# A change to a kernel

A Trainium2 kernel in raw Bass. Each change is traced through the code before it is run; then its result is given, and at the end why.

## The inputs

From the reference program:

~~~python
kernel_name = 'mk_gnn_preln_d4_gnn_r16_1c521f'
~~~

The reference program's inputs, by name, type and shape:

~~~text
x: float32 [3125, 256]
src: int32 [103125]
dst: int32 [103125]
edge_attr_18: float32 [103125, 18]
edge_attr_64: float32 [103125, 64]
edge_type_8: int32 [103125]
edge_weight: float32 [103125]
L0_gnn_Wqkv: float32 [256, 512]
L0_gnn_bqkv: float32 [512]
L0_gnn_Wk_rpe: float32 [18, 128]
L0_gnn_bk_rpe: float32 [128]
L0_gnn_Wq_rpe: float32 [18, 128]
L0_gnn_bq_rpe: float32 [128]
L1_gnn_Wq: float32 [256, 256]
L1_gnn_bq: float32 [256]
L1_gnn_Wk: float32 [256, 256]
L1_gnn_bk: float32 [256]
L1_gnn_Wv: float32 [256, 256]
L1_gnn_bv: float32 [256]
L1_gnn_We: float32 [64, 32]
L1_gnn_be: float32 [32]
L1_gnn_Wo: float32 [256, 256]
L1_gnn_bo: float32 [256]
L1_gnn_ln1_g: float32 [256]
L1_gnn_ln1_b: float32 [256]
L1_gnn_ln2_g: float32 [256]
L1_gnn_ln2_b: float32 [256]
L1_gnn_W1: float32 [256, 1024]
L1_gnn_b1: float32 [1024]
L1_gnn_W2: float32 [1024, 256]
L1_gnn_b2: float32 [256]
L1_gnn_alpha: float32 [1]
L1_gnn_beta: float32 [1]
L2_gnn_weight: float32 [8, 256, 256]
L2_gnn_gamma: float32 [256]
L2_gnn_beta: float32 [256]
L3_gnn_W: float32 [256, 256]
L3_gnn_attn_l: float32 [4, 64]
L3_gnn_attn_r: float32 [4, 64]
L3_gnn_bias: float32 [256]
~~~

## The kernel

This version passes the check below. Parts that the changes do not touch are left out, as marked.

~~~python
from contextlib import ExitStack, contextmanager
import concourse.bass as bass
from concourse import mybir
F32 = mybir.dt.float32
BF16 = mybir.dt.bfloat16
I32 = mybir.dt.int32
ALU = mybir.AluOpType
ACT = mybir.ActivationFunctionType
AX_X = mybir.AxisListType.X
P = 128
N, DIM, E = 3125, 256, 103125
BN = P - 2
# ... lines 13 to 15 left out
G = 8
DUOS = G // 2
TI = 808
ISTEPS = TI // G
# ... lines 20 to 55 left out
            def sbuf(name, shape, dt=F32):
                return ctx.enter_context(nc.sbuf_tensor(f"{label}_{name}", shape, dt))
            @staticmethod
            def sem(name):
                s = nc.alloc_semaphore(f"{label}_{name}")
                sems.append(s)
                return s
# ... lines 63 to 70 left out
def repeated(eng, count):
    return range(count)
def build_constants(pool, C, made):
# ... lines 74 to 80 left out
    link(pool.iota(C.iota_i[:], pattern=[[1, P]], base=0, channel_multiplier=0))
    marks["iota"] = link(pool.tensor_copy(C.iota[:], C.iota_i[:]))
# ... lines 83 to 101 left out
    link(pool.tensor_copy(C.iota_b[:], C.iota[:]))
    for odd in range(2):
        link(pool.tensor_copy(C.columns[:, odd, :], C.iota[:]))
    for i in range(2):
        link(pool.memset(C.columns[:, 1, BN + i:BN + i + 1], float(BN + 1 - i)))
    link(pool.iota(C.iota_i[:, 0:1], pattern=[[0, 1]], base=0, channel_multiplier=-1))
# ... lines 108 to 111 left out
def make_digits(eng, K, lo_i, hi_i, done, link):
# ... lines 113 to 115 left out
    eng.tensor_copy(K.hi_b[:], hi_i[:])
    link(eng.tensor_copy(K.lo_b[:], lo_i[:]))
def make_codes(eng, K, lo_i, hi_i, done, link):
    eng.tensor_scalar(K.seg[:], K.key[:], 1.0, None, ALU.add)
    link(eng.scalar_tensor_tensor(out=lo_i[:], in0=hi_i[:], scalar=float(P), in1=lo_i[:], op0=ALU.mult, op1=ALU.add))
    link(eng.tensor_scalar(lo_i[:], lo_i[:], float(127 * P), float(1 << 16), ALU.add, ALU.mult))
    eng.tensor_copy(K.code, lo_i[:].bitcast(F32)).then_inc(done, 1)
def load_heads(sp, O, landed):
    seg_word = O.rec[0:EP].rearrange("(t q) w -> q t w", q=P)[:, :, O.words["seg"]]
    whole = (TB - 1) * P
    sp.dma_start(O.seg_head[:, 0:TB - 1], seg_word[0, 0:whole].rearrange("(k p) -> p k", p=P)).then_inc(landed, 16)
    sp.dma_start(O.seg_head[0:TLAST, TB - 1:TB], seg_word[0, whole:T].rearrange("(t o) -> t o", o=1)).then_inc(landed, 16)
    sp.dma_start(O.seg_prev[1:P, 0:1], seg_word[P - 1, 0:P - 1].rearrange("(t o) -> t o", o=1)).then_inc(landed, 16)
    sp.dma_start(O.seg_prev[:, 1:TB - 1], seg_word[P - 1, P - 1:whole - 1].rearrange("(k p) -> p k", p=P)).then_inc(landed, 16)
    sp.dma_start(O.seg_prev[0:TLAST, TB - 1:TB], seg_word[P - 1, whole - 1:T - 1].rearrange("(t o) -> t o", o=1)).then_inc(landed, 16)
def store_conts(sp, O, stored):
    sp.dma_start(O.conts.rearrange("(k p) -> p k", p=P), O.cont_key[:]).then_inc(stored, 16)
def load_conts(sp, O, landed):
    sp.dma_start(O.cont_all[:], O.conts.rearrange("(o t) -> o t", o=1).to_broadcast([P, TB * P])).then_inc(landed, 16)
def make_conts(dve, O, step):
    dve.tensor_tensor(O.seg_prev[:], O.seg_prev[:], O.seg_head[:], ALU.is_equal).then_inc(step, 1)
    dve.wait_ge(step, 1)
    dve.tensor_tensor(O.cont_key[:], O.seg_prev[:], O.seg_head[:], ALU.mult).then_inc(step, 1)
class EdgeKeys:
    def __init__(self, order, key, other):
        self.order, self.key, self.other = order, key, other
def sort_all(nc, C, A, x, by_src, by_dst, projected, kv0, q0, acc0, w_attr, attr_weights):
    ps = C.psum
    ROUND = 4
    ROUNDS = ISTEPS // ROUND
    LAYOUT, SPARE, TABLE = 7, 1, 6
    FILLS = 22
    PAIRS_OF_ROUNDS = ISTEPS // (2 * ROUND)
    LAST_ROUND = ISTEPS - PAIRS_OF_ROUNDS * 2 * ROUND
    H = projected.shape[1]
    FA = A["edge_attr_64"].shape[1]
    HALF = G // 2
    KV = kv0.shape[1]
    QW = q0.shape[2]
    QSCALE = 8 ** -0.5
    def at(j, b):
        return lambda k, o: j * (ROUND * k) + (b * k + o)
    def turn_of(j, b):
        return j * (ROUND // 2) + b // 2
    def opening(j, b, n):
        return isinstance(j, int) and j * ROUND + b < n
    def steps(eng, body):
        for j in repeated(eng, ROUNDS):
            for b in range(ROUND):
                body(j, b, (j, b + 1) if b + 1 < ROUND else (j + 1, 0), False)
        body(ROUNDS, 0, None, True)
    def fill_blank(eng, order, part, parts):
        each = -(-STEPS // parts)
        first, end = part * each, min(part * each + each, STEPS)
        eng.dma_start(order.rec[0:EP].rearrange("(s p c) w -> p s (c w)", p=P, c=G)[:, first:end],
                      order.blank[:].rearrange("p c w -> p (c w)").unsqueeze(1).to_broadcast([P, end - first, G * order.width])
                      ).then_inc(order.blanked, 16)
    def rows_main(dram):
        return dram[0:MAIN * P, :].rearrange("(p j) a -> p j a", j=MAIN)
    def rows_rest(dram):
        return dram[MAIN * P:MAIN * P + RCOL * P, :].rearrange("(g p) a -> p g a", p=P)
    with phase(nc, "sort") as ph:
        src_i, dst_i, type_i = (ph.sbuf(name, [P, TI], I32) for name in ("src_i", "dst_i", "type_i"))
        weight = ph.sbuf("weight", [P, TI])
        rel_i = ph.sbuf("rel_i", [P, TI], I32)
# ... lines 181 to 186 stand in the diff
            K.code = codes[:, i, :]
            K.hi_b, K.lo_b = ph.sbuf(f"{name}_hi", [P, TI], BF16), ph.sbuf(f"{name}_lo", [P, TI], BF16)
            K.seg = ph.sbuf(f"{name}_seg", [P, TI])
            K.rec = ph.sbuf(f"{name}_rec", [P, ROUND, G, K.order.width])
            K.pos_i = ph.sbuf(f"{name}_pos_i", [P, ROUND, G], I32)
        hot_hi = ph.sbuf("hot_hi", [P, 2, HALF, P, 2], BF16)
        hot_lo = ph.sbuf("hot_lo", [P, 2, HALF, P, 2], BF16)
        hot_hi_t = ph.sbuf("hot_hi_t", [P, 2, G, P])
        hist = ph.sbuf("hist", [NB, P])
        cum = ph.sbuf("cum", [NB, P])
        full_i = ph.sbuf("full_i", [NB, 2], I32)
        room = ph.sbuf("room", [NB, 1])
        before_row = ph.sbuf("before_row", [NB, 1])
        end_row = ph.sbuf("end_row", [NB, 1])
        duo_i = ph.sbuf("duo_i", [NB, T // 2], I32)
        duo_f = ph.sbuf("duo_f", [NB, T // 2])
        behind = ph.sbuf("behind", [NB, T // 2])
        duo_at = ph.sbuf("duo_at", [1, T // 2])
        duo_hi = ph.sbuf("duo_hi", [1, STEPS])
        duo_lo = ph.sbuf("duo_lo", [1, STEPS])
        starts = ph.sbuf("starts", [NB, P])
        table = ph.sbuf("table", [P, 2, P])
        junk = ph.sbuf("junk", [P, G, 3 * P], BF16)
        earlier = ph.sbuf("earlier", [P, 2, P], BF16)
        base = ph.sbuf("base", [P, 2, G])
        rank = ph.sbuf("rank", [P, 2, G])
        key_cur = ph.sbuf("key_cur", [P, 2, G])
        code_cur = ph.sbuf("code_cur", [P, 2, G], BF16)
        next_hi = ph.sbuf("next_hi", [P, 2, HALF, NB, 2], BF16)
        next_lo = ph.sbuf("next_lo", [P, 2, HALF, P, 2], BF16)
        space = acc0[:].rearrange("p b w -> p (b w)").bitcast(BF16)
        of_hi, of_lo = 2 * ROUND * HALF * NB * 2, 2 * ROUND * HALF * P * 2
        round_hi = space[:, 0:of_hi].rearrange("p (r b m n i) -> p r b m n i", r=2, b=ROUND, m=HALF, n=NB)
        round_lo = space[:, of_hi:of_hi + of_lo].rearrange("p (r b m n i) -> p r b m n i", r=2, b=ROUND, m=HALF, n=P)
        iota_twice = ph.sbuf("iota_twice", [P, P, 2], BF16)
        feat = ph.sbuf("feat", [P, ROUND, G, FA])
        feat_t = ph.sbuf("feat_t", [P, 2, HALF, P])
        feat_out = ph.sbuf("feat_out", [P, 2, G, H])
        duo_w = ph.sbuf("duo_w", [P, 2 * H])
        stats = ph.sbuf("stats", [P, 6])
        moments = ph.sbuf("moments", [P, 2])
        root = ph.sbuf("root", [P, 3])
        shift = ph.sbuf("shift", [P, 1])
        cur = ph.sbuf("cur", [P, DIM])
        cur_t = ph.sbuf("cur_t", [P, 2, P])
        qkv_w = ph.sbuf("qkv_w", [P, 2, QW + KV])
        qkv_b = ph.sbuf("qkv_b", [P, QW + KV])
        kv_row = ph.sbuf("kv_row", [P, KV])
        loads = [(src_i, A["src"]), (dst_i, A["dst"]), (type_i, A["edge_type_8"]), (weight, A["edge_weight"])]
        PARTS = 3
        padded = ph.sem("padded")
        made = ph.sem("made")
        duo_made = ph.sem("duo_made")
        duo_cleared = ph.sem("duo_cleared")
        attr_cleared = ph.sem("attr_cleared")
        x_cleared = ph.sem("x_cleared")
        set_up = ph.sem("set_up")
        x_in = ph.sem("x_in")
        duo_in = ph.sem("duo_in")
        attr_in = ph.sem("attr_in")
        loaded = [ph.sem(f"loaded{k}") for k in range(4)]
        weights_in = ph.sem("weights_in")
        dve_step = ph.sem("dve_step")
        pool_step = ph.sem("pool_step")
        coded = [ph.sem(f"coded{k}") for k in range(2)]
        rel_made = ph.sem("rel_made")
        dve_made, pool_made = [0], [0]
        def link(dve, ins):
            dve_made[0] += 1
            ins.then_inc(dve_step, 1)
            dve.wait_ge(dve_step, dve_made[0])
        def pool_link(pool, ins):
            pool_made[0] += 1
            ins.then_inc(pool_step, 1)
# ... lines 261 to 266 stand in the diff
        feat_turned = ph.sem("feat_turned")
        feat_taken = ph.sem("feat_taken")
        feat_made = ph.sem("feat_made")
        feat_staged = ph.sem("feat_staged")
        feat_stored = [ph.sem(f"feat_stored{b}") for b in range(2)]
        feat_dram = A["edge_attr_64"]
# ... lines 273 to 278 stand in the diff
        def lay_out(dve, counts, done):
            dve.wait_ge(sums, 4 * done + 1)
            link(dve, dve.tensor_copy(hist[:], counts))
            link(dve, dve.tensor_tensor_scan(cum[:], C.ones[0:NB, :], hist[:], 0.0, ALU.mult, ALU.add))
            link(dve, dve.tensor_scalar(full_i[:, 0:1], cum[:, P - 1:P], float(DUO - 1), None, ALU.add))
            link(dve, dve.tensor_scalar(full_i[:, 1:2], full_i[:, 0:1], 8, None, ALU.arith_shift_right))
            dve.tensor_scalar(room[:], full_i[:, 1:2], float(DUO), None, ALU.mult).then_inc(starts_ready, 1)
            dve.wait_ge(starts_ready, 3 * done + 1)
            dve.wait_ge(sums, 4 * done + 2)
            link(dve, dve.tensor_copy(before_row[:], ps[0:NB, LAYOUT, 500:501]))
            dve.scalar_tensor_tensor(out=starts[:], in0=cum[:], scalar=before_row[:], in1=hist[:],
                                     op0=ALU.add, op1=ALU.subtract).then_inc(starts_ready, 1)
            link(dve, dve.tensor_tensor(end_row[:], before_row[:], room[:], ALU.add))
            dve.tensor_scalar(behind[:], duo_f[:], end_row[:], None, ALU.is_ge).then_inc(starts_ready, 1)
        def lay_out_blocks(dve, O, done):
            dve.wait_ge(sums, 4 * done + 4)
            dve.tensor_scalar(O.has_edges[:], ps[:, LAYOUT, 440:440 + NB], 0.0, None, ALU.is_gt)
            link(dve, dve.tensor_scalar(duo_at[:], ps[0:1, LAYOUT, 0:T // 2], float(NB - 1), None, ALU.min))
            duo = duo_at[:].rearrange("o (s m) -> o m s", m=PAIRS)
            link(dve, dve.scalar_tensor_tensor(out=duo_hi[:], in0=duo[:, 3], scalar=32.0, in1=duo[:, 2], op0=ALU.mult, op1=ALU.add))
            link(dve, dve.scalar_tensor_tensor(out=duo_lo[:], in0=duo[:, 1], scalar=32.0, in1=duo[:, 0], op0=ALU.mult, op1=ALU.add))
            dve.scalar_tensor_tensor(out=O.duo_block[:], in0=duo_hi[:], scalar=1024.0, in1=duo_lo[:], op0=ALU.mult, op1=ALU.add)
        def rows_before(pe, done):
            pe.wait_ge(starts_ready, 3 * done + 1)
            pe.matmul(ps[0:NB, LAYOUT, 500:501], C.upper[0:NB, 0:NB], room[:], start=True, stop=True).then_inc(sums, 1)
        def block_sums(pe, done):
            pe.wait_ge(starts_ready, 3 * done + 3)
            pe.transpose(ps[:, LAYOUT, 440:440 + NB], hist[:], C.ident[0:NB, 0:NB]).then_inc(sums, 1)
            pe.matmul(ps[0:1, LAYOUT, 0:T // 2], C.ones[0:NB, 0:1], behind[:], start=True, stop=True).then_inc(sums, 1)
        marks = {}
        class Opening:
            @staticmethod
            def gpsimd(pool):
                for (tile, _), pad in zip(loads, (N, N, 0, 0.0)):
                    pool.memset(tile[:, MAIN + RCOL:TI], pad).then_inc(padded, 1)
                marks.update(build_constants(pool, C, made))
                pool.iota(duo_i[:], pattern=[[DUO, T // 2]], base=0, channel_multiplier=0).then_inc(duo_made, 1)
                pool.memset(duo_w[:], 0.0).then_inc(duo_cleared, 1)
                pool.memset(w_attr[:], 0.0).then_inc(attr_cleared, 1)
                pool.wait_ge(attr_cleared, 1)
                pool.memset(x[96:P], 0.0).then_inc(x_cleared, 1)
                pool.wait_ge(x_cleared, 1)
                pool.memset(x[:, NB - 1, :], 0.0).then_inc(x_cleared, 1)
                pool.memset(hot_hi_t[:], 0.0)
                pool.memset(hot_hi[:], 0.0)
                pool.memset(table[:], 0.0)
                for K in keys_of:
# ... lines 326 to 338 stand in the diff
                    sp.wait_ge(padded, k + 1)
                    sp.dma_start(tile[:, 0:MAIN], dram[0:MAIN * P].rearrange("(p j) -> p j", j=MAIN)).then_inc(loaded[k], 16)
                    with nc.allow_non_contiguous_dma(reason="the last columns hold neighbouring edges in neighbouring partitions"):
                        sp.dma_start(tile[:, MAIN:MAIN + RCOL], dram[MAIN * P:MAIN * P + RCOL * P].rearrange("(g p) -> p g", p=P)
                                     ).then_inc(loaded[k], 16)
                    sp.dma_start(tile[0:RLAST, MAIN + RCOL:MAIN + RCOL + 1],
                                 dram[E - RLAST:E].rearrange("(p o) -> p o", o=1)).then_inc(loaded[k], 16)
                sp.wait_ge(duo_cleared, 1)
                for c in range(2):
                    sp.dma_start(duo_w[c * FA:c * FA + FA, c * H:c * H + H], A["L1_gnn_We"]).then_inc(duo_in, 16)
                sp.wait_ge(attr_cleared, 1)
                for c in range(G // 2):
                    for i, (w, bias) in enumerate(attr_weights):
                        r0 = c * by_src.width
                        cols = slice(i * QW, i * QW + QW)
                        sp.dma_start(w_attr[r0:r0 + by_src.attrs, c % 2, cols], w).then_inc(attr_in, 16)
                        r0 += by_src.words["one"]
                        sp.dma_start(w_attr[r0:r0 + 1, c % 2, cols], bias.rearrange("(o n) -> o n", o=1)).then_inc(attr_in, 16)
                full = (NB - 1) * BN
                sp.wait_ge(x_cleared, 2)
                sp.dma_start(x[0:BN, 0:NB - 1, :], A["x"][0:full].rearrange("(b p) w -> p b w", p=BN)).then_inc(x_in, 16)
                sp.dma_start(x[0:LAST, NB - 1, :], A["x"][full:N]).then_inc(x_in, 16)
                sp.dma_start(qkv_w[:], A["L0_gnn_Wqkv"].rearrange("(k p) n -> p k n", p=P)).then_inc(weights_in, 16)
                sp.dma_start(qkv_b[:], A["L0_gnn_bqkv"].rearrange("(o n) -> o n", o=1).to_broadcast([P, QW + KV])).then_inc(weights_in, 16)
                sp.wait_ge(set_up, 1)
            @staticmethod
            def vector(dve):
                dve.wait_ge(made, marks["iota"])
                dve.tensor_copy(iota_twice[:], bc(C.iota[:], 2))
                dve.memset(earlier[:, 0, :], 1.0)
                dve.wait_ge(made, marks["ones"])
# ... lines 370 to 378 stand in the diff
                            dve.wait_ge(hist_used, j * 2 + r - 1)
                        for b in range(ROUND):
                            ones(j, r, b)
                dve.wait_ge(hist_used, 2 * PAIRS_OF_ROUNDS - 1)
                for b in range(ROUND):
                    ones(PAIRS_OF_ROUNDS, 0, b)
                dve.wait_ge(hist_used, 2 * PAIRS_OF_ROUNDS)
                for b in range(LAST_ROUND - ROUND):
                    ones(PAIRS_OF_ROUNDS, 1, b)
                make_codes(dve, keys_of[0], lo_i, hi_i, coded[0], lambda ins: link(dve, ins))
                dve.wait_ge(duo_made, 1)
                dve.tensor_copy(duo_f[:], duo_i[:])
                dve.wait_ge(set_up, 1)
                one = by_src.words["one"]
                dve.memset(keys_of[0].rec[:, :, :, one:one + 1], 1.0).then_inc(rel_made, 1)
            @staticmethod
            def other_keys(dve):
                dve.wait_ge(loaded[1], 16 * PARTS)
                make_digits(dve, keys_of[1], lo_i, hi_i, coded[1], lambda ins: link(dve, ins))
                make_codes(dve, keys_of[1], lo_i, hi_i, coded[1], lambda ins: link(dve, ins))
                dve.wait_ge(loaded[2], 16 * PARTS)
                dve.scalar_tensor_tensor(out=rel_i[:], in0=src_i[:], scalar=8.0, in1=type_i[:], op0=ALU.mult, op1=ALU.add
                                         ).then_inc(rel_made, 1)
            @staticmethod
            def tensor(pe):
# ... lines 404 to 411 stand in the diff
                                             start=False, stop=False, skip_group_check=True)
# ... lines 413 to 421 stand in the diff
            O, A_, rec = K.order, K.order.attrs, K.rec
            reci = rec[:].bitcast(I32)
            name = O.label
            pos_i = K.pos_i
            hot_ready = ph.sem(f"{name}_hot_ready")
            seg_ready = ph.sem(f"{name}_seg_ready")
            words_ready = ph.sem(f"{name}_words_ready")
            attrs_in = [ph.sem(f"{name}_attrs_in{u}") for u in range(ROUND // 2)]
            turned = ph.sem(f"{name}_turned")
            turned_copied = ph.sem(f"{name}_turned_copied")
            keys_ready = ph.sem(f"{name}_keys_ready")
            ranked = ph.sem(f"{name}_ranked")
            table_ready = ph.sem(f"{name}_table_ready")
            looked_up = ph.sem(f"{name}_looked_up")
            row_used = [ph.sem(f"{name}_row_used{b}") for b in range(2)]
            table_moved = ph.sem(f"{name}_table_moved")
            pos_ready = ph.sem(f"{name}_pos_ready")
            scattered = [ph.sem(f"{name}_scattered{b}") for b in range(ROUND)]
            scatters_begun = ph.sem(f"{name}_scatters_begun")
            words_begun = ph.sem(f"{name}_words_begun")
            loads_begun = ph.sem(f"{name}_loads_begun")
            def sync(sp):
                beside.sync_start(sp)
                def body(j, b, ahead, tail):
                    if tail:
                        sp.wait_ge(scattered[b], j * P)
                        sp.dma_start(rec[:, b, 0:RCOL, 0:A_], rows_rest(attr_dram)).then_inc(attrs_in[0], 16)
                        sp.dma_start(rec[0:RLAST, b, RCOL, 0:A_], attr_dram[E - RLAST:E, :]).then_inc(attrs_in[0], 16)
                    elif b % 2 == 0:
                        sp.wait_ge(scattered[b], j * P)
                        sp.sem_inc(loads_begun, 1)
                        sp.wait_ge(scattered[b + 1], j * P)
                        sp.dma_start(rec[:, b:b + 2, :, 0:A_],
                                     rows_main(attr_dram)[:, bass.ds(at(j, b)(G, 0), 2 * G), :].rearrange("p (s c) a -> p s c a", s=2)
                                     ).then_inc(attrs_in[b // 2], 16)
                    beside.sync(sp, j, b, tail)
                steps(sp, body)
                beside.sync_end(sp)
            def gpsimd(pool):
                pool.wait_ge(O.blanked, 16 * beside.fills)
                def body(j, b, ahead, tail):
                    pool.wait_ge(words_ready, at(j, b)(1, 1))
                    pool.wait_ge(attrs_in[b // 2], j * 16 + (32 if tail else 16))
                    for d in range(PAIRS):
                        pool.wait_ge(pos_ready, at(j, b)(PAIRS, d + 1))
                        pool.sem_inc(scatters_begun, 1)
                        for c in (2 * d, 2 * d + 1):
                            pool.indirect_dma_start(O.rec, bass.IndirectOffsetOnAxis(ap=pos_i[:, b, c:c + 1], axis=0),
                                                    rec[:, b, c, :], None).then_inc(scattered[b], 16)
                steps(pool, body)
            def scalar(act):
                beside.scalar_start(act)
                if prior:
                    act.wait_ge(prior.ranked, 2 * ISTEPS)
                    act.wait_ge(prior.looked_up, G * ISTEPS)
                act.wait_ge(coded[done], 1)
                act.wait_ge(rel_made, done + 1)
                def keys(j, b):
                    u, cols = b % 2, bass.ds(at(j, b)(G, 0), G)
                    act.copy(key_cur[:, u, :], K.code[:, cols])
                    act.copy(code_cur[:, u, :], K.code[:, cols]).then_inc(seg_ready, 1)
                def turn(j, b, h):
                    act.wait_ge(turned, at(j, b)(2, h + 1))
                    act.copy(hot_hi_t[0:NB, b % 2, 4 * h:4 * h + 4, :], ps[0:NB, 0, :].rearrange("k (c e) -> k c e", c=4)
                             ).then_inc(turned_copied, 1)
                def record_words(j, b):
                    cols = bass.ds(at(j, b)(G, 0), G)
                    act.wait_ge(scattered[b], j * P)
                    act.sem_inc(words_begun, 1)
                    for w, src, whole in words:
                        last = act.copy((reci if whole else rec)[:, b, :, O.words[w]], src[:, cols])
# ... lines 493 to 497 left out
                act.copy(table[0:NB, 0, :], starts[:]).then_inc(table_ready, 1)
                record_words(0, 0)
                def body(j, b, ahead, tail):
                    n = at(j, b)
                    for d in range(PAIRS):
                        act.wait_ge(table_moved, n(PAIRS, d + 1))
                        act.wait_ge(looked_up, n(G, 2 * d))
                        act.copy(table[0:NB, (d + 1) % 2, :], ps[0:NB, TABLE, 0:P]).then_inc(table_ready, 1)
# ... lines 506 to 516 left out
            def vector(dve):
                def one_hots(j, b):
                    position_ones(dve, K, hot_hi[:, b % 2, :, 0:NB, :], hot_lo[:, b % 2], bass.ds(at(j, b)(G, 0), G), hot_ready)
# ... lines 520 to 529 left out
                def body(j, b, ahead, tail):
                    n, u = at(j, b), b % 2
                    for h in range(2):
                        dve.wait_ge(keys_ready, n(2, h + 1))
                        for c in range(4 * h, 4 * h + 4):
                            first, mates = (0, P) if c % 2 else (1, 0)
                            end = P * (c % 4) + P
                            last = dve.scalar_tensor_tensor(out=junk[:, c, 0:P + mates].rearrange("p (t e) -> p t e", e=P),
# ... lines 538 to 541 left out
                        for c in range(4 * h, 4 * h + 4):
                            dve.wait_ge(looked_up, n(G, c + 1))
                            dve.scalar_tensor_tensor(out=junk[:, c, 2 * P:3 * P], in0=ps[:, 2 + c % 2, 0:P], scalar=1.0,
# ... lines 545 to 556 left out
            def tensor(pe):
# ... lines 558 to 577 left out
                if prior:
                    pe.wait_ge(prior.ranked, 2 * ISTEPS)
# ... lines 580 to 608 left out
                pe.wait_ge(table_ready, PAIRS * ISTEPS + 1)
# ... lines 610 to 615 left out
        def all_scattered(eng, done_pass):
            for b in range(ROUND):
# ... lines 618 to 620 left out
        class FirstPass:
# ... lines 622 to 629 left out
            def sync(sp, j, b, tail):
                if not opening(j, b, ROUND):
                    sp.wait_ge(feat_turned, at(j, b)(1, 1) - ROUND)
# ... lines 633 to 641 left out
            def vector(dve, j, b, tail):
# ... lines 643 to 645 left out
                position_ones(dve, keys_of[1], next_hi[:, u], next_lo[:, u], bass.ds(at(j, b)(G, 0), G), next_ready)
# ... lines 647 to 653 left out
            def count(pe, u, tiles):
                for c in tiles:
                    last = pe.matmul(ps[0:NB, TABLE, P:2 * P], next_hi[:, u, c // 2, :, c % 2], next_lo[:, u, c // 2, :, c % 2],
                                     start=False, stop=False, skip_group_check=True)
                return last
            @classmethod
            def tensor_count(cls, pe, j, b):
# ... lines 661 to 663 left out
                cls.count(pe, (b + 1) % 2, range(G)).then_inc(next_used, 1)
            @staticmethod
            def multiply(pe, j, b):
                pe.wait_ge(feat_taken, at(j, b)(1, 1))
                for i in range(HALF):
# ... lines 669 to 671 left out
            def tensor(cls, pe, j, b, d, tail):
                if d == 0 and not opening(j, b, 1):
                    cls.multiply(pe, *((j, b - 1) if b else (j - 1, ROUND - 1)))
                if d == 2:
# ... lines 676 to 680 left out
                    for i in range(HALF):
# ... lines 682 to 685 left out
            def tensor_end(cls, pe):
                cls.multiply(pe, ROUNDS, 0)
                pe.wait_ge(next_ready, 2 * ISTEPS)
                cls.count(pe, (ISTEPS + 1) % 2, range(G))
# ... lines 690 to 692 left out
            def scalar_start(act):
                act.wait_ge(set_up, 1)
# ... lines 695 to 697 left out
            def stage(act, j, b):
                act.wait_ge(feat_made, at(j, b)(1, 1))
                act.wait_ge(feat_stored[b % 2], turn_of(j, b) * 16)
                act.copy(feat_out[:, b % 2], ps[:, SPARE, 0:HALF * 2 * H].rearrange("p (c w) -> p c w", c=G)).then_inc(feat_staged, 1)
            @classmethod
            def scalar(cls, act, j, b, d, tail):
                last = None if opening(j, b, 1) else ((j, b - 1) if b else (j - 1, ROUND - 1))
# ... lines 705 to 719 left out
                if d == 3:
                    act.wait_ge(feat_turned, at(j, b)(1, 1))
                    act.copy(feat_t[:, b % 2], ps[:, SPARE, :].rearrange("p (i e) -> p i e", i=HALF)).then_inc(feat_taken, 1)
            @classmethod
            def scalar_end(cls, act):
                cls.stage(act, ROUNDS, 0)
                act.wait_ge(feat_staged, ISTEPS)
# ... lines 727 to 743 left out
        class SecondPass:
            fills = FILLS
            @staticmethod
            def sync_start(sp):
                sp.wait_ge(feat_stored[0], (ISTEPS // 2 + 2) * 16)
                sp.wait_ge(feat_stored[1], ISTEPS // 2 * 16)
# ... lines 750 to 757 left out
            def store(sp, j):
                sp.wait_ge(qkv_staged, j * 2 + 2)
                sp.sem_inc(stores_begun, 1)
                sp.dma_start(kv0[bass.ds(j * BN, BN), :], kv_row[0:BN, :]).then_inc(kv_stored, 16)
            @classmethod
            def sync(cls, sp, j, b, tail):
                if b == 1 and not opening(j, b, ROUND):
# ... lines 765 to 783 left out
            def vector(dve, j, b, tail):
# ... lines 785 to 791 left out
                if b == 0:
# ... lines 793 to 795 left out
                    dve.sem_inc(moments_begun, 1)
# ... lines 797 to 815 left out
            def tensor_start(pe):
                pe.wait_ge(feat_staged, ISTEPS)
# ... lines 818 to 842 left out
            def scalar(act, j, b, d, tail):
# ... lines 844 to 848 left out
                if b == 1 and d == 3:
                    act.wait_ge(shift_ready, j * 2 + 2)
                    act.activation(cur[:], x[:, bass.ds(j, 1), :].rearrange("p o w -> p (o w)"), ACT.Relu,
                                   bias=shift[:], scale=root[:, 2:3]).then_inc(cur_ready, 1)
                if b == 2 and d == 1:
                    act.wait_ge(cur_turned, j + 1)
                    act.copy(cur_t[:], ps[:, SPARE, 0:2 * P].rearrange("p (k e) -> p k e", k=2)).then_inc(cur_copied, 1)
# ... lines 856 to 858 left out
        first = scatter(keys_of[0], A["edge_attr_18"], [("seg", keys_of[0].seg, False), ("lo", keys_of[0].lo_b, False), ("idx", dst_i, True)],
                        FirstPass, ps[0:NB, LAYOUT, 0:P], 0, None)
        second = scatter(keys_of[1], projected, [("seg", keys_of[1].seg, False), ("lo", keys_of[1].lo_b, False), ("idx", src_i, True),
# ... lines 862 to 892 left out
def make_constants(nc, ctx):
    def sb(name, shape, dt=F32):
        return ctx.enter_context(nc.sbuf_tensor(name, shape, dt))
    C = Consts()
    C.psum = ctx.enter_context(nc.psum_tensor("banks", [P, 8, 512], F32))
    C.ident, C.ident_b = sb("ident", [P, P]), sb("ident_b", [P, P], BF16)
    C.lower, C.upper = sb("lower", [P, P]), sb("upper", [P, P])
    C.ones, C.to_next = sb("ones", [P, P]), sb("to_next", [P, P])
    C.zeros_b = sb("zeros_b", [P, P], BF16)
    C.iota, C.iota_i, C.iota_b = sb("iota", [P, P]), sb("iota_i", [P, P], I32), sb("iota_b", [P, P], BF16)
    C.columns, C.minus_p = sb("columns", [P, 2, P]), sb("minus_p", [P, 1])
    C.far_blank = sb("far_blank", [P, DIM + 2 * MOST_HEADS])
    C.far_blanked = nc.alloc_semaphore("far_blanked")
# ... lines 906 to 922 left out
def edge_layer(nc, C, L, label, tab, q, acc, w_attr=None, beside=None):
# ... lines 924 to 930 left out
    QW = L.q_width
# ... lines 932 to 974 left out
    with phase(nc, label) as ph:
# ... lines 976 to 980 left out
        apart = ph.sbuf("apart", [P, G, P], BF16)
        off = ph.sbuf("off", [P, G, P], BF16)
        lo_b = ph.sbuf("lo_b", [P, G], BF16)
# ... lines 984 to 1041 left out
        with ph.block() as block:
# ... lines 1043 to 1067 left out
            def _(pool):
                def body(j, b):
                    r = b % BUFS
                    pool.wait_ge(rec_in[b // LOAD], j * 16 + 16)
                    for c in range(G):
                        if c % 4 == 0:
                            if not first_steps(j, b, BUFS):
                                pool.wait_ge(summed, at(j, b)(PAIRS, c // 2 + 2) - BUFS * PAIRS)
                            pool.sem_inc(gathers_begun, 1)
# ... lines 1077 to 1081 left out
            def _(pe):
                if kind == 3:
                    pe.wait_ge(parts_ready, 5)
                def spread_lo(j, b, h):
# ... lines 1086 to 1092 left out
                    for c in range(4):
                        last = pe.matmul(ps[:, LO_BANKS[h], P * c:P * c + P], lo_b[:, 4 * h + c:4 * h + c + 1].to_broadcast([P, P]),
# ... lines 1095 to 1163 left out
                def turn_scores(j, b):
# ... lines 1165 to 1173 left out
                    pe.sem_inc(turns_begun, 1)
                    bank, c0 = SCORE_AT
                    pe.transpose(ps[0:HG, bank, c0:c0 + P], score[:].rearrange("p g h -> p (g h)"), C.ident[:]).then_inc(score_turned, 1)
                def turn_back(j, b):
# ... lines 1178 to 1187 left out
                    pe.sem_inc(turns_begun, 1)
# ... lines 1189 to 1304 left out
            def _(act):
                ends_rows = C.ends[0:T, 0:OW].rearrange("(i q) w -> q i w", q=2)
                def columns(j, b):
                    act.wait_ge(rec_in[b // LOAD], j * 16 + 16)
                    act.copy(lo_b[:], rec[:, b, :, lo])
                    act.copy(seg_wide[:], rec[:, b, :, seg:seg + 1].to_broadcast([P, G, H])).then_inc(cols_ready, 1)
                def part(j, b, h):
                    act.wait_ge(lo_rows, at(j, b)(2, h + 1))
                    act.activation(apart[:, 4 * h:4 * h + 4, :], ps[:, LO_BANKS[h], :].rearrange("p (c e) -> p c e", c=4), ACT.Abs,
                                   bias=C.minus_p[:]).then_inc(lo_apart, 1)
                def hot_rows(j, b, h):
# ... lines 1316 to 1319 left out
                    act.activation(hot_t[:, b % 2, 4 * h:4 * h + 4, :], apart[:, 4 * h:4 * h + 4, :], ACT.Relu, bias=1.0, scale=-1.0
                                   ).then_inc(hot_t_ready, 1)
                def front(j, b):
                    n = at(j, b)
                    act.wait_ge(front_turned, n(1, 1))
                    if kind == 0:
                        if not first_steps(j, b, 2):
                            act.wait_ge(at_edges, n(DU, 0) - DU)
                        act.copy(attr_t[:, b % 2], ps[0:K, 0, 0:2 * P].rearrange("k (h e) -> k h e", h=2)).then_inc(attrs_copied, 1)
# ... lines 1329 to 1338 left out
                def one_hot(j, b, between=None):
                    n = at(j, b)
                    act.wait_ge(placed, n(2, 2))
                    for c in range(G):
                        last = act.activation(off[:, c, :], C.columns[:, c % 2, :], ACT.Abs, bias=column[:, b % 2, c:c + 1], scale=-1.0)
# ... lines 1344 to 1349 left out
                    act.activation(hot[:, b % 2], off[:], ACT.Relu, bias=1.0, scale=-1.0).then_inc(hot_ready, 1)
# ... lines 1351 to 1353 left out
                def tails(j, b):
                    act.wait_ge(exp_turned, at(j, b)(1, 1))
                    if kind == 0:
                        r = b % BUFS
                        act.copy(kv[:, r, :, koff + DIM:koff + MW], ps[:, 0, EXP_AT:EXP_AT + HG].rearrange("p (c h) -> p c h", c=G))
                        act.copy(kv[:, r, :, koff + MW:koff + OW], ps[:, 7, OW:OW + HG].rearrange("p (c h) -> p c h", c=G)
                                 ).then_inc(tail_copied, 1)
                        return
                    act.copy(kv[:, b % BUFS, :, koff + DIM:koff + OW].rearrange("p c (i h) -> p i c h", i=2),
                             ps[:, 0, 2 * P:2 * P + 2 * HG].rearrange("p (i c h) -> p i c h", i=2, c=G)).then_inc(tail_copied, 1)
                def move_sums(j, b, pairs):
# ... lines 1365 to 1368 left out
                    for m in pairs:
                        act.wait_ge(summed, n(PAIRS, m + 1))
                        if kind == 1:
                            act.copy(acc[:, bass.ds(blocks[m], 1), :].rearrange("p o w -> p (o w)"), ps[:, 6 + m % 2, 0:OW]
                                     ).then_inc(acc_kept, 1)
                            act.copy(pair_sums[ENDS:P, b % HELD, m, :], ps[ENDS:P, 6 + m % 2, 0:OW]).then_inc(sums_copied, 1)
                            continue
                        if not first_steps(j, b, 1):
                            act.wait_ge(added, n(PAIRS, m) - (PAIRS - 1))
                        act.copy(pair_sums[:, b % HELD, m, :], ps[:, 6 + m % 2, 0:OW]).then_inc(sums_copied, 1)
# ... lines 1379 to 1595 left out
def relation_sums(nc, C, O, label, tab, acc):
# ... lines 1597 to 1621 left out
    with phase(nc, label) as ph:
# ... lines 1623 to 1633 left out
        with ph.block() as block:
# ... lines 1635 to 1647 left out
            def _(pool):
                def body(j, b, ahead):
# ... lines 1650 to 1653 left out
                    pool.sem_inc(gathers_begun, 1)
# ... lines 1655 to 1675 left out
            def _(dve):
                dve.tensor_copy(ps[:, IOTA, 0:P], C.iota[:]).then_inc(cleared, 1)
# ... lines 1678 to 1709 left out
    first, end = PARTS[part]
# ... lines 1711 to 1767 left out
def move_parts(act, C, L, S):
    for k in range(TB):
        act.wait_ge(S.conts_summed, k + 1)
        act.copy(S.sums[:, k, 0:L.msg_width], C.psum[:, FAR_BANKS[k % len(FAR_BANKS)], 0:L.msg_width]).then_inc(S.sums_ready, 1)
# ... lines 1772 to 1776 left out
        pool.indirect_dma_start(S.far_dram, bass.IndirectOffsetOnAxis(ap=S.row_i[:, k:k + 1], axis=0), S.sums[:, k, :], None
                                ).then_inc(S.far_out, 16)
# ... lines 1779 to 1798 left out
def exponentials(act, S, part):
    scale = S.shift[:, :, blocks_in(part), :]
    act.wait_ge(S.shift_ready, 2 * part + 2)
    act.activation(scale, scale, ACT.Exp).then_inc(S.scale_ready, 1)
# ... lines 1803 to 1834 left out
def group_join(dve, L, S, home, g, done, extra=0):
# ... lines 1836 to 1858 left out
def split_parts(nc, C, L, ph, S, beside=Alone):
    H, O, MW, OW, ps = L.heads, L.order, L.msg_width, L.out_width, C.psum
    dh = DIM // H
    with ph.block() as block:
        @block.gpsimd
        def _(pool):
            pool.memset(S.conts[:, TB - 1, :], 0.0).then_inc(S.cleared, 1)
            pool.iota(S.dump_i[:], pattern=[[P, TB]], base=FAR_ROWS + 1, channel_multiplier=1).then_inc(S.dump_ready, 1)
# ... lines 1867 to 1891 left out
        def _(act):
            act.copy(S.far[96:P].rearrange("p b w -> p (b w)"), C.far_blank[96:P, 0:1].to_broadcast([P - 96, NB * OW])
# ... lines 1894 to 1951 left out
        last = dve.bn_aggr(out=M.moments[:, b, :], in_=M.stats[:, b, :])
# ... lines 1953 to 1964 left out
def join_and_project(nc, C, L, label, far_dram, home, x, tables, x_kept, h_kept, ln, weights, key_bias, q_scale, heads):
    ps, O = C.psum, L.order
    KV = 2 * DIM
    TURNED = 2
    KV_BANK, Q_BANK = (4, 6), (5, 7)
    with phase(nc, label) as ph:
        S = Parts(ph, L, far_dram)
# ... lines 1972 to 1976 left out
        bias = ph.sbuf("bias", [P, KV + DIM])
# ... lines 1978 to 1999 left out
        class Weights:
            @staticmethod
            def sync(sp):
# ... lines 2003 to 2005 left out
                for cols, (w, vec) in zip(columns, weights):
                    sp.dma_start(weight[:, :, cols], w.rearrange("(k p) n -> p k n", p=P)).then_inc(weights_in, 16)
                    sp.dma_start(bias[:, cols], vec.rearrange("(o n) -> o n", o=1).to_broadcast([P, DIM])).then_inc(weights_in, 16)
                sp.dma_start(key_more[:], key_bias.rearrange("(o n) -> o n", o=1).to_broadcast([P, DIM // heads])).then_inc(weights_in, 16)
            @staticmethod
            def tensor(pe):
                pe.wait_ge(vectors_in, 32)
                pe.wait_ge(weights_in, 112)
                for bank, cols in ((KV_BANK[0], slice(0, KV)), (Q_BANK[0], slice(KV, KV + DIM))):
                    for k in range(2):
                        last = pe.matmul(ps[:, bank, 0:cols.stop - cols.start], offset[:, k:k + 1].to_broadcast([P, P]), weight[:, k, cols],
# ... lines 2017 to 2022 left out
            def scalar(act):
                act.wait_ge(offset_done, 1)
                act.wait_ge(gain_ready, 1)
                for k in range(2):
                    for cols, factor in ((slice(0, KV), gain), (slice(KV, KV + DIM), gain_q)):
                        act.activation(weight[:, k, cols], weight[:, k, cols], ACT.Identity, bias=C.far_blank[:, 0:1], scale=factor[:, k:k + 1]
                                       ).then_inc(weights_scaled, 1)
            @staticmethod
            def vector(dve):
# ... lines 2032 to 2035 left out
                dve.tensor_tensor(bias[:, 0:KV], ps[:, KV_BANK[0], :], bias[:, 0:KV], ALU.add).then_inc(bias_step, 1)
                dve.tensor_tensor(bias[:, KV:KV + DIM], ps[:, Q_BANK[0], 0:DIM], bias[:, KV:KV + DIM], ALU.add).then_inc(bias_step, 1)
                dve.wait_ge(bias_step, 2)
                keys = bias[:, 0:DIM].rearrange("p (h d) -> p h d", h=heads)
                dve.tensor_tensor(keys, keys, key_more[:].unsqueeze(1).to_broadcast([P, heads, DIM // heads]), ALU.add).then_inc(bias_step, 1)
                dve.tensor_scalar(bias[:, KV:KV + DIM], bias[:, KV:KV + DIM], q_scale, None, ALU.mult).then_inc(bias_step, 1)
        S.split_tiles(L, ph.sbuf)
        split_parts(nc, C, L, ph, S, Weights)
        with ph.block() as block:
# ... lines 2045 to 2091 left out
            def _(act):
                def copy_turned(t, i):
# ... lines 2094 to 2099 left out
                    act.copy(hn_t[:, b % 2], ps[:, TURNED + b % 2, 0:2 * P].rearrange("p (k e) -> p k e", k=2)).then_inc(turned_copied, 1)
                exponentials(act, S, 0)
                exponentials(act, S, 1)
                for t in range(GROUPS + 1):
# ... lines 2104 to 2113 left out
                    if inside:
# ... lines 2115 to 2117 left out
                        for i, b in enumerate(members(g)):
                            act.activation(h[:, g % 2, i, :], x[:, b, :], ACT.Relu, bias=M1.shift[:, b:b + 1], scale=M1.root[:, 2, b:b + 1]
                                           ).then_inc(h_ready, 1)
                    copy_turned(t, 4)
                    if inside:
# ... lines 2123 to 2126 left out
                        for i, b in enumerate(members(g)):
                            act.activation(hn[:, g % 2, i, :], h[:, g % 2, i, :], ACT.Identity, bias=M2.shift[:, b:b + 1],
                                           scale=M2.root[:, 2, b:b + 1]).then_inc(hn_ready, 1)
            @block.vector
            def _(dve):
# ... lines 2132 to 2134 left out
                def evacuate(t, i):
# ... lines 2136 to 2141 left out
                    dve.tensor_tensor(stage[:, b % 3, :], ps[:, KV_BANK[b % 2], :], bias[:, 0:KV], ALU.add).then_inc(staged, 1)
                    dve.wait_ge(x_stored[b // GROUP % 2], 16 * (b // GROUP // 2) + 16)
                    dve.tensor_tensor(x[:, b, :], ps[:, Q_BANK[b % 2], 0:DIM], bias[:, KV:KV + DIM], ALU.add).then_inc(q_kept, 1)
# ... lines 2145 to 2180 left out
def join_and_forward(nc, C, L, label, far_dram, home, x, rel, x_kept, h_kept, out_w, out_b, alpha_dram, ln, w1, b1, w2, b2, beta_dram, rel_w):
# ... lines 2182 to 2191 left out
    with phase(nc, label) as ph:
        S = Parts(ph, L, far_dram)
# ... lines 2194 to 2271 left out
        with ph.block() as block:
# ... lines 2273 to 2312 left out
            def _(pe):
                count = {"turn": 0, "out": 0, "forward": 0, "tables": 0}
                def turn(rows):
                    t = count["turn"]
# ... lines 2317 to 2321 left out
                    count["turn"] += 1
                    return t
                def banks_free():
                    pe.wait_ge(y_ready, count["out"])
                    pe.wait_ge(x_ready, count["forward"])
                    pe.wait_ge(staged, CHUNKS * count["tables"])
# ... lines 2328 to 2330 left out
                def multiply_out(b, t):
# ... lines 2332 to 2337 left out
                    count["out"] += 1
# ... lines 2339 to 2351 left out
                def second(b):
# ... lines 2353 to 2358 left out
                    count["forward"] += 1
# ... lines 2360 to 2362 left out
                def chunks(b, t):
                    pe.wait_ge(turned_copied, t + 1)
                    for c in range(CHUNKS):
                        if count["tables"]:
# ... lines 2367 to 2371 left out
                    count["tables"] += 1
# ... lines 2373 to 2408 left out
            def _(act):
                readers = []
                def copy_turned(multiplied, value):
# ... lines 2412 to 2415 left out
                    act.copy(turned_t[:, t % 3], ps[:, TURNED + t % 2, 0:2 * P].rearrange("p (k e) -> p k e", k=2)).then_inc(turned_copied, 1)
                    readers.append((multiplied, value))
                def norm_y(b):
                    act.wait_ge(M1.shift_ready, 2 * (b // GROUP) + 2)
                    act.activation(yn[:, b % 3, :], y[:, b // GROUP % 2, b % GROUP, :], ACT.Identity, bias=M1.shift[:, b:b + 1],
                                   scale=M1.root[:, 2, b:b + 1]).then_inc(yn_ready, 1)
                def gelus(b):
                    if b >= 2:
                        act.wait_ge(forward_done, b - 1)
                    for f in range(FB):
                        if f % FH == 0:
                            act.wait_ge(hidden_mult, 2 * b + f // FH + 1)
                        act.activation(hidden[:, b % 2, f, :], ps[:, HIDDEN + f // FH, P * (f % FH):P * (f % FH) + P], ACT.Gelu,
                                       bias=bias1[:, f:f + 1]).then_inc(hidden_ready, 1)
                def norm_x(b):
                    act.wait_ge(M2.shift_ready, 2 * (b // GROUP) + 2)
                    act.activation(h2[:, b % 3, :], x[:, b, :], ACT.Relu, bias=M2.shift[:, b:b + 1], scale=M2.root[:, 2, b:b + 1]
                                   ).then_inc(h2_ready, 1)
                def evacuate(b):
                    for c in range(CHUNKS):
# ... lines 2436 to 2439 left out
                        act.copy(stage[:, n % SLOTS, :], ps[:, CHUNK_BANK[c], :]).then_inc(staged, 1)
# ... lines 2441 to 2515 left out
def batch_norm_and_tables(nc, C, label, agg, x, right, feat, gamma_dram, beta_dram, w_dram, att_l_dram, att_r_dram):
# ... lines 2517 to 2521 left out
    with phase(nc, label) as ph:
# ... lines 2523 to 2566 left out
        with ph.block() as block:
# ... lines 2568 to 2619 left out
            def _(act):
# ... lines 2621 to 2630 left out
                def norm(b):
# ... lines 2632 to 2634 left out
                    act.activation(h[:, b % 3, :], x[:, b, :], ACT.Relu, bias=shift[:, b:b + 1], scale=root[:, 2, b:b + 1]
                                   ).then_inc(h_ready, 1)
                def copy_turned(b):
# ... lines 2638 to 2640 left out
                    act.copy(h_t[:, b % 2], ps[:, TURNED + b % 2, 0:2 * P].rearrange("p (k e) -> p k e", k=2)).then_inc(turned_copied, 1)
                def evacuate(b):
# ... lines 2643 to 2646 left out
                    act.copy(stage[:, b % 3, :], ps[:, PRODUCT + b % 4, 0:WIDE]).then_inc(staged, 1)
# ... lines 2648 to 2722 left out
def combine(nc, C, L, label, far_dram, home, target, bias_dram, out):
    O = L.order
    with phase(nc, label) as ph:
        S = Parts(ph, L, far_dram)
        bias = ph.sbuf("bias", [P, DIM])
# ... lines 2728 to 2731 left out
        class Bias(Alone):
            @staticmethod
            def sync(sp):
                sp.dma_start(bias[:], bias_dram.rearrange("(o n) -> o n", o=1).to_broadcast([P, DIM])).then_inc(bias_in, 16)
            @staticmethod
            def vector(dve):
                dve.wait_ge(bias_in, 16)
                for g in range(GROUPS):
                    group = target[:, group_of(g), :]
                    dve.tensor_tensor(group, group, bias[:].unsqueeze(1).to_broadcast([P, GROUP, DIM]), ALU.add).then_inc(bias_added, 1)
# ... lines 2742 to 2769 left out
def build(nc, A, out):
    with ExitStack() as ctx:
        C = make_constants(nc, ctx)
        by_src = make_order(nc, ctx, "by_src", 18, 32, one=18, seg=19, lo=20, idx=21)
        by_dst = make_order(nc, ctx, "by_dst", 32, 40, seg=32, lo=33, idx=34, rel=35, weight=36)
        C.orders = (by_src, by_dst)
        x = ctx.enter_context(nc.sbuf_tensor("x", [P, NB, DIM], F32))
        def table(name, rows, cols):
            return nc.dram_tensor(name, (rows, cols), F32, kind="Internal").ap()
        C.ends = table("ends", TB * P, DIM + 2 * MOST_HEADS)
        C.far_tables = [(heads, table(f"far{i}", FAR_ROWS + TB * P, DIM + 2 * heads))
                        for i, heads in enumerate((16, 8, A["L3_gnn_attn_l"].shape[0]))]
# ... lines 2782 to 2835 left out
~~~

## The check

Each version is built for the chip and then run in the instruction-level simulator with its race detector on. The run must end, and the outputs must be finite and agree with the reference within bounds. A version can fail by a data race, a semaphore race, a deadlock, NaN or inf, wrong values, a read of memory that it has not written, or a refusal by the build. The simulator fills memory that was never written with NaN and refuses most reads of bytes that still belong to an earlier tile. The race detector takes semaphore waits and drains, with what follows from them, as order. Queue order serves between TensorE's matmuls and transposes, except in the row-tile case below; on another engine it does not order a compute instruction's write after an earlier compute instruction's read, whatever the distance. It also counts as data races, when nothing orders them, two engines on one PSUM bank and 32-partition quadrant, reads included; two matmuls from different row tiles of one tiling mode into one bank and quadrant; and two Pool instructions in which different Q7 cores both read or both write the same 16 partitions, the cores being counted from each operand's start partition. A wait on an engine's compute instruction covers its earlier compute instructions. Most reads of SBUF or PSUM bytes last written under another tensor's name are refused, padding included.

## Change 1, to the kernel above

~~~diff
--- before.py
+++ after.py
@@ -181,6 +181,7 @@
         hi_i = rel_i
         lo_i = ph.sbuf("lo_i", [P, TI], I32)
         codes = ph.sbuf("codes", [P, 2, TI], BF16)
+        lo_f = ph.sbuf("lo_f", [P, TI])
         keys_of = (EdgeKeys(by_src, src_i, dst_i), EdgeKeys(by_dst, dst_i, src_i))
         for i, K in enumerate(keys_of):
             name = K.order.label
@@ -261,6 +262,9 @@
             pool.wait_ge(pool_step, pool_made[0])
         hist_ready = ph.sem("hist_ready")
         hist_used = ph.sem("hist_used")
+        digits_ready = ph.sem("digits_ready")
+        lo_spread = ph.sem("lo_spread")
+        hist_lo_ready = ph.sem("hist_lo_ready")
         sums = ph.sem("sums")
         feat_in = [ph.sem(f"feat_in{b}") for b in range(ROUND)]
         feat_last = ph.sem("feat_last")
@@ -273,6 +277,8 @@
         starts_ready = ph.sem("starts_ready")
         def position_ones(dve, K, hi_out, lo_out, cols, ready):
             for out, digit, size in ((hi_out, K.hi_b, NB), (lo_out, K.lo_b, P)):
+                if out is None:
+                    continue
                 dve.tensor_tensor(out, iota_twice[:, 0:size, :].unsqueeze(1).to_broadcast([P, HALF, size, 2]),
                                   digit[:, cols].rearrange("p (m i) -> p m i", i=2).unsqueeze(2).to_broadcast([P, HALF, size, 2]),
                                   ALU.is_equal).then_inc(ready, 1)
@@ -326,13 +332,31 @@
                     pool.memset(K.rec[:], 0.0)
                     pool.memset(K.order.seg_prev[:], 0.0)
                     pool.memset(K.order.seg_head[:], 0.0)
-                pool.memset(junk[:, 0, 0:1], 0.0).then_inc(set_up, 1)
+                pool.memset(junk[:, 0, 2 * P:2 * P + 1], 0.0).then_inc(set_up, 1)
             @staticmethod
             def scalar(act):
                 act.wait_ge(made, marks["by_src"])
                 for k in range(2):
                     act.wait_ge(loaded[k], 16 * PARTS)
                 fill_blank(act, by_src, 0, 1)
+                act.wait_ge(digits_ready, 1)
+                act.copy(lo_f[:], keys_of[0].lo_b[:]).then_inc(lo_spread, 1)
+                def low_ones(t, r):
+                    first = t * (ROUND * G) + (ROUND - 1) * G
+                    apart = junk[:, HALF * r:HALF * r + HALF, 0:2 * P].rearrange("p m (n i) -> p m n i", i=2)
+                    if t >= 2:
+                        act.wait_ge(hist_lo_ready, t - 1)
+                    for c in range(G):
+                        if (t, c) == (0, 0):
+                            act.wait_ge(lo_spread, 1)
+                        last = act.activation(apart[:, c // 2, :, c % 2], C.iota[:], ACT.Abs, bias=lo_f[:, first + c:first + c + 1], scale=-1.0)
+                    last.then_inc(lo_spread, 1)
+                    if t >= 2:
+                        act.wait_ge(hist_used, t - 1)
+                    act.wait_ge(lo_spread, t + 2)
+                    act.activation(round_lo[:, r, ROUND - 1], apart, ACT.Relu, bias=1.0, scale=-1.0).then_inc(hist_lo_ready, 1)
+                for t in range(2 * PAIRS_OF_ROUNDS + 1):
+                    low_ones(t, t % 2)
             @staticmethod
             def sync(sp):
                 for k, (tile, dram) in enumerate(loads):
@@ -370,9 +394,10 @@
                 dve.tensor_copy(earlier[:, 1, :], C.lower[:])
                 dve.wait_ge(loaded[0], 16 * PARTS)
                 make_digits(dve, keys_of[0], lo_i, hi_i, coded[0], lambda ins: link(dve, ins))
+                dve.sem_inc(digits_ready, 1)
                 def ones(j, r, b):
                     cols = bass.ds(j * (2 * ROUND * G) + (r * ROUND + b) * G, G)
-                    position_ones(dve, keys_of[0], round_hi[:, r, b], round_lo[:, r, b], cols, hist_ready)
+                    position_ones(dve, keys_of[0], round_hi[:, r, b], None if b == ROUND - 1 else round_lo[:, r, b], cols, hist_ready)
                 for j in repeated(dve, PAIRS_OF_ROUNDS):
                     for r in range(2):
                         if not (isinstance(j, int) and j == 0):
@@ -404,8 +429,9 @@
                 counts = ps[0:NB, LAYOUT, 0:P]
                 pe.wait_ge(made, marks["zeros"])
                 pe.matmul(counts, C.zeros_b[:, 0:NB], C.zeros_b[:], start=True, stop=False, skip_group_check=True)
-                def count(ready, r, steps_in):
+                def count(ready, low_ready, r, steps_in):
                     pe.wait_ge(hist_ready, ready)
+                    pe.wait_ge(hist_lo_ready, low_ready)
                     for b in range(steps_in):
                         for c in range(G):
                             last = pe.matmul(counts, round_hi[:, r, b, c // 2, :, c % 2], round_lo[:, r, b, c // 2, :, c % 2],
@@ -413,9 +439,11 @@
                     last.then_inc(hist_used, 1)
                 for j in repeated(pe, PAIRS_OF_ROUNDS):
                     for r in range(2):
-                        count(j * (4 * ROUND) + (r + 1) * (2 * ROUND), r, ROUND)
-                count(PAIRS_OF_ROUNDS * (4 * ROUND) + 2 * ROUND, 0, ROUND)
-                count(2 * ISTEPS, 1, LAST_ROUND - ROUND)
+                        t = 2 * j + r
+                        count((t + 1) * (2 * ROUND - 1), t + 1, r, ROUND)
+                rounds = 2 * PAIRS_OF_ROUNDS + 1
+                count(rounds * (2 * ROUND - 1), rounds, 0, ROUND)
+                count(2 * ISTEPS - rounds, rounds, 1, LAST_ROUND - ROUND)
                 pe.matmul(counts, C.zeros_b[:, 0:NB], C.zeros_b[:], start=False, stop=True, skip_group_check=True).then_inc(sums, 1)
                 pe.wait_ge(set_up, 1)
         def scatter(K, attr_dram, words, beside, counts, done, prior):
~~~

### Trace

1. The hunks, in order.
 - `lo_f`: new SBUF tile [P, 808] F32, 3232 bytes per partition.
 - New semaphores `digits_ready`, `lo_spread`, `hist_lo_ready`.
 - `position_ones` skips an output that is `None`.
 - The Pool marker memset on `junk` moves from column 0 to column 2P = 256.
 - `Opening.scalar` gains a copy into `lo_f` and a loop `low_ones` for t = 0..2·PAIRS_OF_ROUNDS. It uses `junk[:, 4r:4r+4, 0:256]` as scratch and writes `round_lo[:, r, 3]`.
 - The vector stream gains `dve.sem_inc(digits_ready, 1)` and passes `None` for the low one-hot at b == 3.
 - PE's `count` gains a wait on `hist_lo_ready`, and its `hist_ready` thresholds change.

2. Constants. ISTEPS = 808/8 = 101, PAIRS_OF_ROUNDS = 101//8 = 12 and LAST_ROUND = 101 − 96 = 5. The full rounds are t = 0..24, and one step is left (t = 25, b = 0). NB = 25, from 3125 rows in blocks of 126.

3. Is `lo_f` filled from finished bytes? `make_digits` ends with `link(eng.tensor_copy(K.lo_b[:], lo_i[:]))`. `link` increments `dve_step` on that copy and then waits for it on DVE. The `sem_inc` follows that wait, so it cannot fire early, although a bare sequencer increment would not signal completion on its own. ACT waits `digits_ready` 1 and copies bf16 to F32. Later DVE code that is shown (`make_codes`) writes `seg`, `lo_i` and `code`, not `lo_b`, so the read has no later writer.

4. Is `C.iota` written before ACT reads it? ACT's own wait is on `marks["by_src"]`, whose place relative to iota is in left-out lines. The order does not rest on it: DVE executes `dve.wait_ge(made, marks["iota"])` before it increments `digits_ready`, and ACT waits on that.

5. Do the columns agree? The DVE slice for (j, r, b) starts at 64j + 8(4r + b) = 32t + 8b. For b = 3 that is 32t + 24. `first = t * 32 + 24` is the same: 24 at t = 0, 408 at t = 12, 792 at t = 24, ending at 799. Step 100, columns 800..807, is `ones(12, 1, 0)` with b = 0, so DVE still writes its low half.

6. Values. Abs(−iota + lo) is an integer distance. For lo in 0..127 it is at most 127 and exact in bf16. Any larger distance would stay above 1 after rounding. Relu(1 − d) is 1 at d = 0 and 0 elsewhere, which equals the `is_equal` result. The index `[c // 2, :, c % 2]` matches the (m, i) split in `position_ones`, and PE reads with the same index.

7. Is all of `apart` written before the Relu? c = 0..7 covers m = 0..3 and i = 0, 1, each over 128 values of n, which is every element. The eighth activation increments `lo_spread`, and ACT waits for it. Values: the copy gives 1; after t = 0 it is 2 and the wait is `t + 2` = 2; at t = 12 it is 14; at t = 24 it is 26. Only ACT increments it, so no other increment can meet the wait. The first read of `lo_f` is behind the wait for 1.

8. Scratch reuse. At t the Abs writes overwrite what the Relu of t − 2 read. That Relu was increment t − 1 of `hist_lo_ready`, and `act.wait_ge(hist_lo_ready, t - 1)` waits for it: 1 at t = 2, 23 at t = 24. Queue order alone would not have served for a write after a read.

9. Reuse of `round_lo[:, r, 3]`. PE's count of round t − 2 is increment t − 1 of `hist_used`. The line `act.wait_ge(hist_used, t - 1)` stands before the Relu, so the matmul reads are over. DVE uses the same threshold j·2 + r − 1 for the other steps.

10. PE thresholds. A full round now yields 4 high and 3 low increments, 7 = 2·ROUND − 1. At t = 0 PE waits for 7, at t = 23 for 168, and for t = 24 for 25·7 = 175. The last wait is 2·101 − 25 = 177 = 175 + 2, which the last step supplies. `low_ready` is t + 1, then 25 and 25 again. ACT supplies exactly 25, and the last count reads only b = 0.

11. Deadlock? ACT at t needs PE rounds up to t − 2. PE round t − 2 needs Relu t − 2, already issued, and DVE's round t − 2. DVE needs only `hist_used` of earlier rounds. The `by_src` blank DMA is issued before ACT enters the loop, and the histogram waits on nothing from ACT's later `scalar_start`. The chain has no cycle.

12. Who else touches `junk`? Pool writes column 256 of row 0; ACT uses 0..255, so the moved memset removes the overlap. In the scatter, DVE writes `junk[:, c, 0:P + mates]` on bytes that ACT read. Which line orders that? `keys_ready` is raised in left-out lines, but `lay_out` has `dve.wait_ge(sums, 4 * done + 1)`. `sums` is raised by PE after the count that waited for `hist_lo_ready` 25, the last Relu. The exact call place of `lay_out` is unprinted, yet `table` is copied from its `starts` before the scatter's ACT steps. Column 256 meets DVE's later write to 2P:3P; DVE waited `set_up` 1 in the opening.

13. Legality. The Trainium skill's ScalarE page gives out = func(scale·in + bias), with bias an immediate or a per-partition operand; `lo_f` is F32 and [P, 1] as sliced. `bias=1.0, scale=-1.0` with Relu and an AP bias with Abs both occur elsewhere in the kernel. Patterns have at most three free dimensions. ACT writes SBUF only, so no PSUM bank is involved.

14. Aliases and room. `round_lo` stays a view of `acc0`, 9792 bf16 used together with `round_hi`, unchanged. The 3232 bytes of `lo_f` and three semaphores are small growth; the totals cannot be formed from the printed lines.

15. `position_ones` callers other than the histogram that are printed (`one_hots`, FirstPass) pass both outputs, so `hot_ready` and `next_ready` keep two increments a step.

16. Weighing. No fault was met. The riskiest new access is the ACT scratch in `junk` against DVE's later writes there, closed by PE's `hist_lo_ready` wait before `sums` and DVE's wait on `sums`. The forecast is that the version passes, with some doubt left for space and unprinted lines.

Verdict before the run: it passes the check (chance of passing: 88 in 100).

### Result

The version passed the check.

## Why change 1 passed

A near version failed with a data race:

~~~text
RaceCondition: Single-core race (core 0)
WRITE(sort_junk) without proper synchronization with prior op READ(sort_junk) which is Activation instruction #11, but this WRITE is only synchronized with Activation instructions through #0.
Prior Instruction I-7775 : ACT Activation wait:S[sort_lo_spread]>=2 out=[dt.bfloat16@acc0_set+4672:[[14400, 128], [1, 1024]]] in=[dt.bfloat16@sort_junk_set:[[3072, 128], [384, 4], [1, 256]], 1, -1, 0] func=ActivationFunctionType.Relu  update:S[sort_hist_lo_ready]++1
Current Instruction I-140 :  PL Memset out=[dt.bfloat16@sort_junk_set:[[3072, 128], [1, 1]]] mode=Const constant=0  update:S[sort_set_up]++1
~~~

From that version to this one:

~~~diff
--- before.py
+++ after.py
@@ -333,5 +333,5 @@
                     pool.memset(K.order.seg_prev[:], 0.0)
                     pool.memset(K.order.seg_head[:], 0.0)
-                pool.memset(junk[:, 0, 0:1], 0.0).then_inc(set_up, 1)
+                pool.memset(junk[:, 0, 2 * P:2 * P + 1], 0.0).then_inc(set_up, 1)
             @staticmethod
             def scalar(act):
~~~

The new scratch `apart` borrows `junk`, which Pool also touched with its marker memset. ACT reaches `low_ones` after `marks["by_src"]`, `loaded`, `digits_ready` and its own `lo_spread`; none of these waits on `set_up`, and Pool waits on nothing from ACT's loop. So the memset and ACT's scratch accesses have no order in either direction.

The near version kept `junk[:, 0, 0:1]`. Its message pairs I-7775, the Relu behind `lo_spread` >= 2 that reads four rows of `[1, 256]` from `sort_junk`, with I-140, the Pool memset of one element at the start of that tensor, which is element 0 of row 0 of the same scratch. The order reached only Activation #0, while the Relu is #11.

The deciding rule comes from the message: a write needs a semaphore path from another engine's earlier read of the same bytes. `pool.memset(junk[:, 0, 2 * P:2 * P + 1], 0.0)` needs none, because `apart` spans columns 0..255 and the memset writes column 256. DVE's later write to `2 * P:3 * P` follows `dve.wait_ge(set_up, 1)`. In the kernel before the change ACT had no scratch in `junk`, so column 0 was safe there.

Reuse inside the scratch is closed by `act.wait_ge(hist_lo_ready, t - 1)`.

The trace in hindsight. The forecast was right. Step 12 decided it: it names the Pool memset, puts it at column 256 beside ACT's 0..255, and says the move removes the overlap, which is the near version's pair. Recounted: thresholds 7, 168, 175 and 177, 25 `hist_lo_ready` increments, `lo_spread` up to 26, columns 24, 408 and 792..799, and 9792 bf16 elements all hold. Step 12 rested on the unprinted call place of `lay_out`, step 6 on a digit range whose lines are left out, and step 14 on a space total that cannot be formed. The pass settles all three for the build and simulator; a chip was not run.

To carry over. When a change borrows an existing SBUF tile as scratch on another engine, list every other read and write of that tile, one-element marker memsets included, and for each find either disjoint columns or order by semaphore waits or drains against the new reads and writes.
